# A change to a kernel

A Trainium2 kernel in Tile. Each change is traced through the code before it is run; then its result is given, and at the end why.

## The inputs

From the reference program:

~~~python
kernel_name = 'mk_flamingo_gated_d2_seqx_r2_5f9576'
~~~

The reference program's inputs, by name, type and shape:

~~~text
x: float32 [8, 100, 512]
ctx_1024: float32 [8, 722, 512]
mask_BxS2_ik0: int32 [8, 722]
g_xattn: float32 [2]
g_ffn: float32 [2]
L0_xattn_Wq: float32 [512, 512]
L0_xattn_bq: float32 [512]
L0_xattn_Wk: float32 [512, 512]
L0_xattn_bk: float32 [512]
L0_xattn_Wv: float32 [512, 512]
L0_xattn_bv: float32 [512]
L0_ffn_w1_w: float32 [2048, 512]
L0_ffn_w1_s: float32 [2048]
L0_ffn_w2_w: float32 [2048, 512]
L0_ffn_w2_s: float32 [2048]
L0_ffn_h1_w: float32 [2048, 2048]
L0_ffn_h1_s: float32 [2048]
L0_ffn_h2_w: float32 [2048, 2048]
L0_ffn_h2_s: float32 [2048]
L0_ffn_w3_w: float32 [512, 2048]
L0_ffn_w3_s: float32 [512]
L1_xattn_Wq: float32 [512, 512]
L1_xattn_bq: float32 [512]
L1_xattn_Wk: float32 [512, 512]
L1_xattn_bk: float32 [512]
L1_xattn_Wv: float32 [512, 512]
L1_xattn_bv: float32 [512]
L1_xattn_Wo: float32 [512, 512]
L1_xattn_bo: float32 [512]
L1_ffn_w_gate: float32 [2048, 512]
L1_ffn_w_up: float32 [2048, 512]
L1_ffn_w_down: float32 [512, 2048]
~~~

## The kernel

This version passes the check below. Parts that the changes do not touch are left out, as marked.

~~~python
import math
from contextlib import ExitStack
import concourse.bass as bass
import concourse.tile as tile
from concourse import mybir
from concourse._compat import with_exitstack
from concourse.masks import make_identity
F32 = mybir.dt.float32
F32R = mybir.dt.float32r
BF16 = mybir.dt.bfloat16
FP8 = mybir.dt.float8e4
I32 = mybir.dt.int32
U16 = mybir.dt.uint16
AF = mybir.ActivationFunctionType
ALU = mybir.AluOpType
AX = mybir.AxisListType
PSUM = bass.MemoryType.PSUM
ET = mybir.EngineType
ORDERED = {ET.PE, ET.DVE, ET.Activation, ET.Pool, ET.SP}
B, S, D = 8, 100, 512
SK = 722
H, W = 16, 32
T = B * S
P = 128
KC = D // P
HID = 2048
HC = HID // P
HALF = SK // 2
NK = 6
PARTS = ([(0, 384), (384, 338)], [(0, 362), (362, 360)])
SPLIT_PARTS = [(0, 242), (242, 240), (482, 240)]
KEYS = (
# ... lines 33 to 35 left out
TH, BH = T // 2, B // 2
EPS = 1e-5
MASK_C = 10000.0
MAGIC = 12582912.0
LOWEST = -3.0e38
HIGH = 1.0 - 2.0**-13
LEAP = 4096.0
BY_TANH = range(B - 3)
MM = 1.0 / 600
def flow(tc: tile.TileContext, a: dict, out: bass.AP, verdict):
    nc = tc.nc
    short = verdict is not None
    top = ExitStack()
    top.enter_context(tc.manual_schedule(engines=ORDERED))
    def pool(es, name, bufs=1, side="left", **kw):
        name = name if short else name + "_all"
        return es.enter_context(
            tc.tile_pool(name=name, bufs=bufs, side=side, reuse_waits="tile", **kw)
        )
    const = pool(top, "const")
    small = pool(top, "small", 4)
    rows = pool(top, "rows", 2)
    kv_even = pool(top, "kv_even")
    wts = pool(top, "wts")
    xts = pool(top, "xts")
    ps_sc = pool(top, "ps_sc", 4, space=PSUM)
    ps_p = pool(top, "ps_p", 2, space=PSUM)
    ps_t = pool(top, "ps_t", 2, space=PSUM)
    rooms = {}
    def load(name, shape, tag, home=const, src=None):
        t = home.tile(shape, F32, tag=tag, name=tag)
        nc.sync.dma_start(t, a[name] if src is None else src)
        return t
    def room(shape, name, dtype=F32):
        return wts.tile(shape, dtype, tag="w", name=name, bufs=3)
    def more_room(shape, name, dtype=F32):
        return rooms["more"].tile(shape, dtype, tag="w", name=name)
    def half_room(shape, name, dtype=F32):
        return wts.tile(shape, dtype, tag="half", name=name, bufs=2)
    def weights(src, shape, name):
        t = room(shape, name)
        nc.sync.dma_start(t, src)
        return t
    def in_halves(src, name):
        chunks = []
        for h in range(2):
            t = half_room([P, KC // 2, D], name)
            nc.sync.dma_start(t, src[:, h * KC // 2 : (h + 1) * KC // 2, :])
            chunks += [t[:, c, :] for c in range(KC // 2)]
        return chunks
    def four(tag, dtype=F32):
        return [xts.tile([P, TH], dtype, tag=f"{tag}{c}", name=f"{tag}{c}") for c in range(KC)]
    state = {"fill": iter(()), "owed": 0.0, "pace": 1.0, "spare": iter(())}
    def take(us):
        state["owed"] += us * state["pace"]
        while state["owed"] > 0:
            spent = next(state["fill"], None)
            if spent is None:
                state["owed"] = 0.0
                return
            state["owed"] -= spent
    def refill(made, pace=1.0):
        state["fill"] = made
        state["pace"] = pace
        state["owed"] = 0.0
    mv = const.tile([S, B, 2], F32, tag="mv", name="mv")
    def ln_stats(b):
        st = small.tile([S, 6], F32, tag="st", name="st")
        nc.vector.bn_stats(st, x[:, b, :])
        nc.vector.bn_aggr(mv[:, b, :], st)
    def ln_root(b0, b1, by_scalar=False):
        n = b1 - b0
        v = small.tile([S, n], F32, tag="ln_v", name="ln_v")
        nc.vector.tensor_scalar_add(v, mv[:, b0:b1, 1], EPS)
        r = small.tile([S, n], F32, tag="ln_r", name="ln_r")
        if by_scalar:
            nc.scalar.activation(r, v, AF.Sqrt)
            nc.vector.reciprocal(r, r)
        else:
            nc.gpsimd.tensor_tensor(r, v, root[:, :n], ALU.pow)
        return v, r
    def ln_rstd(v, r):
        n = v.shape[1]
        u = small.tile([S, n], F32, tag="ln_u", name="ln_u")
        nc.vector.tensor_mul(u, r, r)
        nc.vector.tensor_mul(u, u, v)
        nc.vector.tensor_scalar(u, u, -0.5, 1.5, ALU.mult, ALU.add)
        rstd = small.tile([S, n], F32, tag="ln_rstd", name="ln_rstd")
        nc.vector.tensor_mul(rstd, r, u)
        return rstd
    def ln_apply(dst, b, rstd):
        nc.vector.tensor_scalar(dst, x[:, b, :], mv[:, b, 0:1], rstd, ALU.subtract, ALU.mult)
    def ln_turned(h, by_scalar):
        rstd = ln_rstd(*ln_root(h * BH, (h + 1) * BH, by_scalar))
        def normal(i):
            xn = rows.tile([S, D], F32, tag="row", name="xn")
            ln_apply(xn, h * BH + i, rstd[:, i : i + 1])
            return xn
        xn = normal(0)
        yield None, None
        for i in range(BH):
            pt = ps_t.tile([P, KC, S], F32, tag="pst", name="ps_xn")
# ... lines 138 to 143 left out
    def load_ctx(i, part, beside=None):
        k0, kn = PARTS[i // B][part]
        t = rooms["ctx"].tile([P, KC, PARTS[0][0][1]], F32, tag="ctxT", name=f"ctxT{i}_{part}")
        if beside is None:
            nc.sync.dma_start(t[:, :, :kn], a["ctxT"][i % B][:, :, k0 : k0 + kn])
        else:
            for c in range(KC):
                nc.sync.dma_start(beside[0][:, c, :], beside[1][:, c, :])
                nc.sync.dma_start(t[:, c, :kn], a["ctxT"][i % B][:, c, k0 : k0 + kn])
        ctx_tiles[i, part] = t
    def split_ctx(i, part, idle=False):
        k0, kn = SPLIT_PARTS[part]
        sets = [
            rooms["ctx"].tile([P, KC, SPLIT_PARTS[0][1]], F32R, tag=t, name=t, bufs=2)
# ... lines 158 to 160 left out
        for half in range(2):
            cs = slice(half * KC // 2, (half + 1) * KC // 2)
            raw = rooms["ctx"].tile([P, KC // 2, SPLIT_PARTS[0][1]], F32, tag="ctx_raw", name="ctx_raw")
# ... lines 164 to 175 left out
        ctx_tiles[i, part] = sets
    def split_weights(src, rooms3, name, by_vector=True):
        raws = []
        for half in range(2):
            raw = half_room([P, KC // 2, D], name)
            nc.sync.dma_start(raw, src[:, half * KC // 2 : (half + 1) * KC // 2, :])
            raws.append(raw)
        sets = []
        yield sets
        halves = [slice(half * KC // 2, (half + 1) * KC // 2) for half in range(2)]
        sets += [home([P, KC, D], f"{name}_{t}", F32R) for home, t in zip(rooms3, "gm")]
        g, m = sets
        for cs, raw in zip(halves, raws):
# ... lines 189 to 217 left out
    def projections(i, wk, wv, bk, more):
        home = rooms["kv_odd"] if i % 2 else kv_even
        layer = i // B
        kT = home.tile([P, KC, SK], F32, tag="kT", name=f"kT{i}")
        v = [home.tile([P, NK, D // 2], F32, tag=f"v{h}", name=f"v{h}_{i}") for h in range(2)]
        if more and not layer:
            load_ctx(i + 1, 0)
        def make_split():
            for part, (k0, kn) in enumerate(SPLIT_PARTS):
# ... lines 227 to 231 left out
                for oc in range(KC):
                    ps = ps_p.tile([P, 512], F32, tag="ps", name="ps_k")
# ... lines 234 to 243 left out
                for half in range(2):
                    cols = slice(half * 256, (half + 1) * 256)
                    for kc, (r0, rn) in enumerate(KEYS[1]):
                        if not k0 <= r0 < k0 + kn:
                            continue
                        ps = ps_p.tile([P, 512], F32, tag="ps", name="ps_v")
# ... lines 250 to 257 left out
        def make():
            for part, (k0, kn) in enumerate(PARTS[layer]):
# ... lines 260 to 266 left out
                for oc, c in order:
                    if c == 0:
                        sums[oc] = home.tile([P, 512], F32, tag=tag, name="ps_k")
# ... lines 270 to 285 left out
                for kc, (r0, rn) in enumerate(KEYS[layer]):
                    if not k0 <= r0 < k0 + kn:
                        continue
                    ps = ps_p.tile([P, 512], F32, tag="ps", name="ps_v")
# ... lines 290 to 304 left out
    def queries(h, wq, bq, xT, dst, by_scalar=False):
# ... lines 306 to 313 left out
        for oc in range(KC):
            ps = ps_t.tile([P, 512], F32, tag="pst", name="ps_q")
# ... lines 316 to 327 left out
    def turned_room():
        return [
            rooms["pT"].tile([P, TH], F32, tag="pT", name="xT", bufs=6) for _ in range(KC)
        ]
    def attention(layer, kv, follow, qT, bias_of, between, beyond, wo, bv, bo, pick):
        gate = tg[:S, layer : layer + 1]
        def scores(b, oc, h, kT, bias, ps, m2):
            cols = slice(h * HALF, (h + 1) * HALF)
            q0 = b % BH * S
            sc = []
            for j in range(4):
                rs = slice(j * W, (j + 1) * W)
                t = ps_sc.tile([P, 512], F32, tag="sc", name="sc")
                nc.tensor.matmul(
                    t[:S, :HALF],
                    qT[b // BH][oc][rs, q0 : q0 + S],
                    kT[rs, oc, cols],
                    start=True,
                    stop=True,
                )
                sc.append(t)
            for j in range(4):
                nc.vector.tensor_tensor_reduce(
                    ps[j][:, cols],
                    sc[j][:S, :HALF],
                    bias[:, cols],
                    1.0,
                    LOWEST,
                    ALU.add,
                    ALU.max,
                    m2[:, j, h : h + 1],
                )
        def exponents(oc, ps, m2, sums):
            negm = small.tile([S, 4], F32, tag="negm", name="negm")
            nc.vector.reduce_max(negm, m2, axis=AX.X, negate=True)
            yield
            for j in range(4):
# ... lines 365 to 372 left out
        def turn(ps, c, vector):
            k0, kn = KEYS[layer][c]
            bank = ps_t.tile([P, 512], F32, tag="pst", name="ps_pT")
            pt = bank[:, : 4 * S].rearrange("p (j s) -> p j s", j=4)
            for j in range(4):
                nc.tensor.transpose(pt[:kn, j, :], ps[j][:, k0 : k0 + kn], ident[:S, :S])
            sb = rooms["pT"].tile([P, 4, S], F32, tag="pT", name="pT", bufs=6)
            if vector and c % 2:
                nc.vector.tensor_copy(sb[:kn], pt[:kn])
            else:
                nc.scalar.copy(sb[:kn], pt[:kn])
            return sb, bank[:, 4 * S : 5 * S]
        def values(oc, v, pT, o, oT):
            for c, (k0, kn) in enumerate(KEYS[layer]):
                for j in range(4):
                    cols = slice((4 * oc % 8 + j) * W, (4 * oc % 8 + j + 1) * W)
                    nc.tensor.matmul(
                        o[j * W : (j + 1) * W, :],
                        v[oc // 2][:kn, c, cols],
                        pT[c][:kn, j, :],
                        start=(c == 0),
                        stop=(c == NK - 1),
                    )
            nc.vector.tensor_copy(oT[:, oc, :], o)
        def finish(b, oT, sums):
            rinv = small.tile([S, H], F32, tag="rinv", name="rinv")
            nc.vector.reciprocal(rinv, sums)
            yield
            if wo is None:
                pt = ps_t.tile([P, 512], F32, tag="pst", name="ps_ob")
# ... lines 403 to 405 left out
                t = rows.tile([S, D], F32, tag="row", name="t")
# ... lines 407 to 409 left out
                    rinv.unsqueeze(2).to_broadcast([S, H, W]),
                    ALU.mult,
                )
                nc.vector.tensor_add(t, t, bv)
            else:
                pr = ps_t.tile([P, 512], F32, tag="pst", name="ps_rT")
                nc.tensor.transpose(pr[:H, :S], rinv, ident[:S, :S])
                yield
                rT = small.tile([H, S], F32, tag="rT", name="rT")
                nc.vector.tensor_copy(rT, pr[:H, :S])
                yield
                pt = ps_t.tile([P, KC, S], F32, tag="pst", name="ps_r")
                for c in range(KC):
                    nc.tensor.matmul(pt[:, c, :], pick[c // 2][:, c % 2, :, :], rT, start=True, stop=True)
                yield
                nc.vector.tensor_mul(oT, oT, pt)
                yield
                ps = ps_t.tile([P, 512], F32, tag="pst", name="ps_wo")
                for c in range(KC):
                    nc.tensor.matmul(
                        ps[:S, :], oT[:, c, :], wo[c], start=(c == 0), stop=(c == KC - 1)
                    )
                yield
                t = rows.tile([S, D], F32, tag="row", name="t")
                nc.vector.tensor_add(t, ps[:S, :], bo)
            yield
            nc.vector.scalar_tensor_tensor(x[:, b, :], t, gate, x[:, b, :], ALU.mult, ALU.add)
            ln_stats(b)
        held = None
        exps = ending = iter(())
        def settle():
            b0, oc0, v0, ps0, oT0, sums0 = held
            vector = layer == 0 or b0 < B - 1
            dealt = (0, 4) if vector else (0, 2, 4)
            got = []
            for c in range(NK):
                got.append(turn(ps0, c, vector))
                take(0.74)
                if c in dealt:
                    next(exps, None)
                next(state["spare"], None)
            values(oc0, v0, [g[0] for g in got], got[NK - 2][1], oT0)
            if oc0 < KC - 1:
                return iter(())
            end = finish(b0, oT0, sums0)
            next(end)
            return end
        nxt = kv
        for b in range(B):
            for _ in state["fill"]:
                pass
            kT, v = nxt[:2]
            nxt = follow(b)
            refill(nxt[2], 0.88 if layer and b < B - 1 else 1.0)
            bias = bias_of(b)
            sums = small.tile([S, H], F32, tag="sums", name="sums")
            if layer:
                oT = xts.tile([P, KC, S], F32, tag=f"xc{2 + b % 2}", name="oT")
            else:
                oT = rooms["oT"].tile([P, KC, S], F32, tag="oT", name="oT")
            for oc in range(KC):
                ps = [rooms["p"].tile([S, SK], F32, tag="p", name="p") for _ in range(4)]
                m2 = small.tile([S, 4, 2], F32, tag="m2", name="m2")
                scores(b, oc, 0, kT, bias, ps, m2)
                for i in range(5):
                    next(exps, None)
                    take(0.66)
                    if i:
                        next(ending, None)
                for _ in exps:
                    pass
                scores(b, oc, 1, kT, bias, ps, m2)
                exps = exponents(oc, ps, m2, sums)
                for _ in range(3):
                    take(0.73)
                    next(ending, None)
                for _ in ending:
                    pass
                next(exps)
                between(b, oc)
                if held is not None:
                    ending = settle()
                held = (b, oc, v, ps, oT, sums)
                beyond(b, oc)
        def last():
            for _ in exps:
                yield
            take(1.5)
            for _ in settle():
                yield
        return last()
    WT = F32R if short else F32
    COST = TH / 2400 * (1 if short else 4) + 0.016
    def block(src, shape, name):
        w = room(shape, name, WT)
        nc.gpsimd.dma_start(w, src)
        return w
    def split(two, cols, src):
        if short:
            nc.scalar.copy(two[0][:, cols], src)
            nc.vector.tensor_sub(two[1][:, cols], src, two[0][:, cols].bitcast(F32))
        else:
            nc.scalar.copy(two[0][:, cols], src)
    HI_LO = (("xa", "xc"), ("xb", "xa")) if short else (("xa",), ("xb",))
    def normalised(h, tags, by_scalar=False):
        xs = list(zip(*[four(t, WT) for t in tags]))
        for cols, pt in ln_turned(h, by_scalar):
            if pt is not None:
                for c in range(KC):
                    split(xs[c], cols, pt[:, c, :])
            yield xs
    def product(acc, w, ins):
        for c, two in enumerate(ins):
            for k, part in enumerate(two):
                nc.tensor.matmul(
                    acc[:, :TH],
                    w[:, c, :],
                    part,
                    start=(c == 0 and k == 0),
                    stop=(c == len(ins) - 1 and k == len(two) - 1),
                )
                if (c, k) < (len(ins) - 1, len(two) - 1):
                    yield COST
    def feed_forward(hf, xs, sets, work, hooks):
        everything = slice(0, TH)
        def parts(home, oc):
            tags = ("hi", "lo") if short else ("hi",)
            return [
                home(oc).tile([P, TH], WT, tag=f"{t}{oc}", name=f"{t}{oc}") for t in tags
            ]
        h = []
        for op in range(HC // 2):
            w = block(a["w12"][op], [P, 2, 2, KC, P], "w12")
            next(work[0], None)
            for j in range(2):
                oc = 2 * op + j
                acc = []
                for m in range(2):
                    acc.append(ps_sc.tile([P, 512], F32, tag="sc", name="ps_h"))
                    yield from product(acc[m], w[:, m, j, :, :], xs)
                    if m == 0:
                        g = homes[1, 0].tile([P, TH], F32, tag="g", name="g", bufs=2)
                        nc.scalar.activation(
                            g, acc[0][:, :TH], AF.Silu, scale=scales["w1_s"][:, oc : oc + 1]
                        )
                        yield COST
# ... lines 556 to 559 left out
                split(two, everything, g)
                h.append(two)
                yield COST
        for layer, m in enumerate(("h1", "h2")):
            outs = []
            for oc in range(HC):
                w = block(a[m + "_w"][oc], [P, HC, P], m)
                acc = ps_sc.tile([P, 512], F32, tag="sc", name="ps_h")
                yield from product(acc, w, h)
                g = homes[1, 0].tile([P, TH], F32, tag="g", name="g", bufs=2)
                nc.scalar.activation(
# ... lines 571 to 573 left out
                split(two, everything, g)
                outs.append(two)
                next(work[1 + layer], None)
                yield COST
            h = outs
            for _ in work[1 + layer]:
                pass
        hooks[0]()
        yT = four("xc")
        acc = [ps_sc.tile([P, 512], F32, tag="sc", name="ps_w3") for _ in range(KC)]
        for q in range(HC // KC):
            w = block(a["w3_w"][q], [P, KC, D], "w3")
            if q == HC // KC - 1:
                hooks[1]()
            for oc in range(KC):
                cols = slice(oc * P, (oc + 1) * P)
                for c in range(KC):
                    for k, part in enumerate(h[q * KC + c]):
# ... lines 592 to 596 left out
                        yield COST
                if q == HC // KC - 1:
                    nc.scalar.activation(
                        yT[oc], acc[oc][:, :TH], AF.Identity, scale=s3g[:, oc : oc + 1]
                    )
        hooks[2]()
        for i in range(BH):
            pt = ps_t.tile([P, 512], F32, tag="pst", name="ps_y")
# ... lines 605 to 613 left out
    def inspections():
        blocks = [a["w12"][i].rearrange("p a b c d -> p (a b c d)") for i in range(HC // 2)]
        blocks += [a[m][i].rearrange("p a b -> p (a b)") for m in ("h1_w", "h2_w") for i in range(HC)]
        blocks += [a["w3_w"][i].rearrange("p a b -> p (a b)") for i in range(HC // KC)]
        n = HID // 2
        blocks = [src[:, h * n : (h + 1) * n] for src in blocks for h in range(2)]
        home = rooms["seen"]
        seen = home.tile([P, n], I32, tag="seen", name="seen")
        part = home.tile([P, n], I32, tag="part", name="part")
        nc.gpsimd.memset(seen, 0)
        def fetch(src):
            w = home.tile([P, n], F32, tag="w_seen", name="w_seen", bufs=2)
            nc.gpsimd.dma_start(w, src)
            return w
# ... lines 628 to 636 left out
        worst = small.tile([P, 1], F32, tag="worst", name="worst")
        nc.vector.reduce_max(worst, seen, axis=AX.X)
        yield
        pt = ps_t.tile([P, 512], F32, tag="pst", name="ps_seen")
        nc.tensor.transpose(pt[:1, :P], worst, ident)
        most = small.tile([1, 1], F32, tag="most", name="most")
# ... lines 643 to 646 left out
    NAMES = ("w_gate", "w_up", "w_down")
    def mean_weights():
        for name in NAMES:
            sums = small.tile([P, 8], F32, tag="w_sums", name="w_sums")
            for i in range(8):
                w = half_room([P, HID // 2], name)
                cols = slice(i % 2 * HID // 2, (i % 2 + 1) * HID // 2)
                nc.sync.dma_start(w, a[name][i // 2][:, cols])
                yield
                nc.scalar.activation(w, w, AF.Abs, accum_out=sums[:, i : i + 1])
            yield
            row = small.tile([P, 1], F32, tag="w_row", name="w_row")
            nc.vector.reduce_sum(row, sums, axis=AX.X)
            yield
            tot = ps_t.tile([P, 512], F32, tag="pst", name="ps_mean")
            nc.tensor.matmul(tot[:, 0:1], ones, row, start=True, stop=True)
            mean = const.tile([P, 1], F32, tag=name + "_m", name=name + "_m")
            nc.vector.tensor_scalar(mean, tot[:, 0:1], 1.0 / (D * HID), 1e-5, ALU.mult, ALU.max)
            inv = const.tile([P, 1], F32, tag=name + "_i", name=name + "_i")
            nc.vector.reciprocal(inv, mean)
            quant[name] = mean, inv
        mg, mu, md = (quant[name][0] for name in NAMES)
        k = [const.tile([P, 1], F32, tag=f"q_k{i}", name=f"q_k{i}") for i in range(5)]
# ... lines 670 to 675 left out
    dram = top.enter_context(
        tc.tile_pool(name="dram" if short else "dram_all", bufs=1, space=bass.MemoryType.DRAM)
    )
    def quantise_weights():
        pieces = [(name, i) for name in NAMES for i in range(8)]
        for name in NAMES:
            quant[name] += (dram.tile([P, 4, HID], FP8, tag=name, name=name + "_dram"),)
        def fetch(name, i):
            w = half_room([P, HID // 2], name)
            cols = slice(i % 2 * HID // 2, (i % 2 + 1) * HID // 2)
            nc.sync.dma_start(w, a[name][i // 2][:, cols])
            return w, cols
        ahead = fetch(*pieces[0])
        yield
        for k, (name, i) in enumerate(pieces):
# ... lines 691 to 695 left out
            t = rows.tile([P, HID // 2], FP8, tag="row", name="w_small")
            nc.vector.tensor_scalar(t, w, 1.0, None, ALU.min, saturate=False)
            nc.sync.dma_start(quant[name][2][:, i // 2, cols], t)
            yield
    def fetch_quantised():
        for name in NAMES:
            t = more_room([P, 4, HID], name + "_q", FP8)
            nc.sync.dma_start(t, quant[name][2])
            quant[name] = quant[name][:2] + (t,)
    factors = const.tile([S, B, 3], F32, tag="factors", name="factors")
    turned_rows, roots = {}, {}
    def token_roots(b0, b1):
        v, r = ln_root(b0, b1)
        for b in range(b0, b1):
            roots[b] = v[:, b - b0 : b - b0 + 1], r[:, b - b0 : b - b0 + 1]
    def quantised_token_rows(b):
        k = quant["k"]
        rstd = ln_rstd(*roots[b])
        yield
        xn = rows.tile([S, D], F32, tag="row", name="xn4")
        ln_apply(xn, b, rstd)
        yield
        am = small.tile([S, 1], F32, tag="q_am", name="q_am")
        nc.vector.reduce_max(am, xn, axis=AX.X, apply_absolute_value=True)
        nc.vector.tensor_scalar_max(am, am, 1e-5)
        yield
        s = small.tile([S, 1], F32, tag="q_s", name="q_s")
        nc.vector.reciprocal(s, am)
        nc.vector.tensor_scalar_mul(s, s, 127.0)
        nc.vector.tensor_scalar(xn, xn, s, MAGIC, ALU.mult, ALU.add)
        yield
        xq = rows.tile([S, D], BF16, tag="xq", name="xq", bufs=1)
        nc.vector.tensor_scalar(xq, xn, MAGIC, 127.0, ALU.subtract, ALU.min)
        yield
        f = factors[:, b, :]
        if b in BY_TANH:
            nc.vector.tensor_mul(f[:, 0:1], am, k[0][:S])
            nc.vector.tensor_scalar(f[:, 1:2], am, am, k[1][:S], ALU.mult, ALU.mult)
        else:
            nc.vector.tensor_mul(f[:, 0:1], am, k[3][:S])
            nc.vector.tensor_mul(f[:, 1:2], am, k[4][:S])
        nc.vector.tensor_scalar_mul(f[:, 2:3], f[:, 1:2], 127.0)
        turned_rows[b] = xq
    def turn_token_rows(b):
        xq = turned_rows[b]
        pt = ps_t.tile([P, 8, S], BF16, tag="pst", name="ps_xq")
        for c in range(KC):
            nc.tensor.transpose(pt[:, c, :], xq[:, c * P : (c + 1) * P], ident_bf[:S, :S])
        if b % 2 == 0:
            turned_rows["pair"] = xts.tile([P, 2, KC, S], BF16, tag=f"xb{b // 2}", name="xqT")
        turned_rows[b] = turned_rows["pair"][:, b % 2]
        nc.scalar.copy(turned_rows[b], pt[:, :KC, :])
    def hidden_rows(b):
        xqT = turned_rows[b]
        h = room([S, HID], "hid")
        m4 = small.tile([S, 4], F32, tag="q_m4", name="q_m4")
        for oc in range(HID // 512):
            cols = slice(oc * 512, (oc + 1) * 512)
            acc = []
            for name, home, tag in (("w_gate", ps_sc, "sc"), ("w_up", ps_p, "ps")):
                ps = home.tile([P, 512], F32, tag=tag, name="ps_gu")
                acc.append(ps)
                for c in range(KC):
                    nc.tensor.matmul(
                        ps[:S, :],
                        xqT[:, c, :],
                        quant[name][2][:, c, cols],
                        start=(c == 0),
                        stop=(c == KC - 1),
                    )
                    if c < KC - 1:
                        yield STEP
                if len(acc) == 1:
                    g = rows.tile([S, 512], F32, tag="row", name="g4")
                    func = AF.Tanh if b in BY_TANH else AF.Silu
                    nc.scalar.activation(g, ps[:S, :], func, scale=factors[:, b, 0:1])
                    yield STEP
            if b in BY_TANH:
                nc.vector.scalar_tensor_tensor(g, g, 1.0, acc[0][:S, :], ALU.add, ALU.mult)
            nc.vector.tensor_mul(h[:, cols], g, acc[1][:S, :])
            nc.vector.reduce_max(
                m4[:, oc : oc + 1], h[:, cols], axis=AX.X, apply_absolute_value=True
            )
            yield STEP
        return h, m4
    STEP = D / 2400 + 0.002
    def quantised_hidden(b, h, m4):
        am = small.tile([S, 1], F32, tag="q_am", name="q_am")
        nc.vector.reduce_max(am, m4, axis=AX.X)
        nc.vector.tensor_scalar(am, am, factors[:, b, 1:2], 1e-5, ALU.mult, ALU.max)
        s = small.tile([S, 1], F32, tag="q_s", name="q_s")
        nc.vector.reciprocal(s, am)
        nc.vector.tensor_mul(s, s, factors[:, b, 2:3])
        fd = small.tile([S, 1], F32, tag="fd", name="fd")
        nc.vector.tensor_mul(fd, am, quant["k"][2][:S])
        hq = rooms["q2"].tile([S, HID], BF16, tag="hq", name="hq", bufs=2)
        engine = nc.gpsimd if b < B - 2 else nc.vector
        engine.tensor_scalar(h, h, s, MAGIC, ALU.mult, ALU.add)
        engine.tensor_scalar(hq, h, -MAGIC, 1.0, ALU.add, ALU.mult)
        return hq, fd
    def down_rows(b, hq, fd):
        hqT = rooms["q2"].tile([P, HC, S], BF16, tag="hqT", name="hqT", bufs=2)
        for q in range(2):
            pt = ps_t.tile([P, 8, S], BF16, tag="pst", name="ps_hq")
            for c in range(8):
                k = q * 8 + c
                nc.tensor.transpose(pt[:, c, :], hq[:, k * P : (k + 1) * P], ident_bf[:S, :S])
            nc.scalar.copy(hqT[:, q * 8 : (q + 1) * 8, :], pt)
            yield 0.5
        ps = ps_p.tile([P, 512], F32, tag="ps", name="ps_down")
        for c in range(HC):
            nc.tensor.matmul(
                ps[:S, :],
                hqT[:, c, :],
                quant["w_down"][2][:, c // KC, (c % KC) * D : (c % KC + 1) * D],
                start=(c == 0),
                stop=(c == HC - 1),
            )
            if c < HC - 1:
                yield STEP
        y = rows.tile([S, D], F32, tag="row", name="y4")
        nc.vector.scalar_tensor_tensor(y, ps[:S, :], fd, x[:, b, :], ALU.mult, ALU.add)
        nc.sync.dma_start(out[b], y)
        yield STEP
    def ffn_quantised():
        held = None
        for b in range(B - 1):
            h, m4 = yield from hidden_rows(b)
            now = quantised_hidden(b, h, m4)
            if held is not None:
                yield from down_rows(b - 1, *held)
            held = now
        yield from down_rows(B - 2, *held)
    left, right = ExitStack(), ExitStack()
    if short:
        rooms["seen"] = pool(left, "seen")
    masks = pool(left, "masks", 2)
    rooms["ctx"] = pool(left, "ctx0", 3)
    rooms["kv_odd"] = pool(right, "kv_odd0", side="right")
    rooms["p"] = pool(right, "p0", 8, side="right")
    rooms["pT"] = pool(right, "pT0", side="right")
    rooms["oT"] = pool(right, "oT0", 2, side="right")
    bk = load("L0_bk", [P, KC], "bk0")
    wk = room([P, KC, D], "wk0")
    load_ctx(0, 0, (wk, a["L0_Wk"]))
    wv = weights(a["L0_Wv"], [P, KC, D], "wv0")
    x = const.tile([S, B, D], F32, tag="x", name="x")
# ... lines 843 to 846 left out
    bq = load("L0_bq", [P, KC], "bq0")
    bv = load(None, [S, D], "brow", const, a["L0_bv"].partition_broadcast(S))
    gates = const.tile([P, 4], F32, tag="gates", name="gates")
    nc.sync.dma_start(gates[:, 0:2], a["g_xattn"].partition_broadcast(P))
    nc.sync.dma_start(gates[:, 2:4], a["g_ffn"].partition_broadcast(P))
    ident = const.tile([P, P], F32, tag="ident", name="ident")
    make_identity(nc, ident)
    ident_bf = const.tile([P, P], BF16, tag="ident_bf", name="ident_bf")
    nc.vector.tensor_copy(ident_bf, ident)
    ones = const.tile([P, P], F32, tag="ones", name="ones")
    nc.vector.memset(ones, 1.0)
    zero = const.tile([S, 1], F32, tag="zero", name="zero")
    nc.vector.memset(zero, 0.0)
    root = const.tile([S, BH], F32, tag="root", name="root")
    nc.vector.memset(root, -0.5)
    tg = const.tile([P, 4], F32, tag="tg", name="tg")
    def mask_bias(b):
        mf = masks.tile([S, SK], F32, tag="mask", name="mask")
# ... lines 865 to 872 left out
        mm = small.tile([S, 1], F32, tag="mask_m", name="mask_m")
# ... lines 874 to 877 left out
    biases = {}
    kv = projections(0, wk, wv, bk, True)
    refill(kv[2])
    qT = [four("xa"), four("xb")]
    for b in range(BH):
        ln_stats(b)
    made = queries(0, wq, bq, turned_room(), qT[0])
    next(made)
    take(19.5)
    for i, _ in enumerate(made):
        take(1.1)
        if i >= BH:
            ln_stats(i)
    made = queries(1, wq, bq, turned_room(), qT[1])
    next(made)
    take(2.2)
    for _ in made:
        take(1.1)
    nc.scalar.activation(tg, gates, AF.Tanh)
    for _ in mask_bias(0):
        pass
    wk1 = weights(a["L1_Wk"], [P, KC, D], "wk1")
    bk1 = load("L1_bk", [P, KC], "bk1")
    later = {}
    def follow0(b):
        if b + 1 < B:
            return projections(b + 1, wk, wv, bk, True)
        later["kv"] = projections(B, wk1, later["wv"], bk1, False)
        return later["kv"]
    entering = iter(())
    def between0(b, oc):
        nonlocal entering
        for _ in range(4 if 4 * (b * KC + oc) < 2 * (HC // 2 + 2 * HC + HC // KC) else 0):
            next(inspected, None)
        if (b, oc) in ((B - 1, KC - 3), (B - 1, KC - 2)):
            next(inspected, None)
        if oc == 1 and b + 1 < B:
            state["spare"] = mask_bias(b + 1)
            next(state["spare"])
        if oc == 2:
            for _ in state["spare"]:
                pass
        if (b, oc) == (B - 2, KC - 1):
            later["wv"] = weights(a["L1_Wv"], [P, KC, D], "wv1")
            entering = normalised(0, HI_LO[0])
    def beyond0(b, oc):
        if (b, oc) >= (B - 2, KC - 1):
            later["xs"] = next(entering)
    ending = attention(0, kv, follow0, qT, lambda b: biases[b], between0, beyond0, None, bv, None, None)
    for _ in inspected:
        pass
    for _ in state["fill"]:
        pass
    left.close()
    scales = {k: load(k, [P, HC], k) for k in ("w1_s", "w2_s", "h1_s", "h2_s")}
    s3g = load(None, [P, KC], "s3", const, a["w3_s"].rearrange("o (c p) -> p (o c)", p=P))
    nc.vector.tensor_scalar_mul(s3g, s3g, tg[:, 2:3])
    homes = {(1, 0): pool(left, "hidden1a")}
    def home_1(oc):
        return homes[1, 2 * oc // HC]
    def home_2(oc):
        return homes[2, 0]
    def nothing(*_):
        pass
    def second_tokens():
        for later["xs"] in normalised(1, HI_LO[1], True):
            yield
    means, quantising = mean_weights(), quantise_weights()
    def beside_first():
        for _ in range(HC // 4):
            for n in range(2):
                for _ in range(1 + n):
                    next(means)
                yield
    def beside_hidden():
        for i in range(HC):
            for _ in range(2 if i % 4 == 3 else 1):
                next(means, None)
            yield
    def beside_second():
        tokens = second_tokens()
        for i in range(HC):
            if i % 3 == 0:
                next(tokens, None)
            next(quantising)
            yield
        for _ in tokens:
            pass
# ... lines 966 to 974 left out
    for _ in ending:
# ... lines 976 to 979 left out
    for _ in state["fill"]:
        pass
    second = {}
    def second_queries():
        wq = in_halves(a["L1_Wq"], "wq1")
        bq = load("L1_bq", [P, KC], "bq1")
        second["bq"] = bq
        second["qT"] = [four("xb")]
        made = queries(0, wq, bq, four("xc"), second["qT"][0], True)
        next(made)
        yield
        yield
        yield from made
    def keys_ahead():
        second["wk"] = split_weights(a["L1_Wk"], [more_room] * 3, "wk1")
        next(second["wk"])
        yield
    def make_room():
        left.close()
        rooms["more"] = pool(left, "more", 3)
        rooms["ctx"] = pool(ctx1, "ctx1")
        for sets in second["wk"]:
            second["wk"] = sets
        split_ctx(B + 1, 0, True)
        second["wv"] = split_weights(a["L1_Wv"], [room] * 3, "wv1", False)
        next(second["wv"])
    def make_values():
        next(second["wv"])
    def make_more_room():
        right.close()
        rooms["kv_odd"] = pool(right, "kv_odd1", side="right")
        rooms["p"] = pool(right, "p1", 8, side="right")
        rooms["pT"] = pool(right, "pT1", side="right")
    def end_values():
        for sets in second["wv"]:
            second["wv"] = sets
    def after(*parts):
        for part in parts:
            yield from part
    ctx1 = ExitStack()
    refill(
        feed_forward(
            1,
            later["xs"],
            (home_2, home_1, home_2),
            (quantising, after(quantising, second_queries()), keys_ahead()),
            [make_room, make_values, make_more_room, end_values],
        )
    )
    for _ in state["fill"]:
        pass
    second["wq"] = in_halves(a["L1_Wq"], "wq1")
    wo = []
    bo = load(None, [S, D], "brow", const, a["L1_bo"].partition_broadcast(S))
    pick = []
    def output_bias():
        for g in range(2):
            t = xts.tile([H, 2, 4, W], F32, tag=f"xc{g}", name="pick")
# ... lines 1038 to 1043 left out
            )
            pick.append(t)
        bv = rows.tile([S, D], F32, tag="row", name="bv1")
        nc.sync.dma_start(bv, a["L1_bv"].partition_broadcast(S))
        wo.extend(in_halves(a["L1_Wo"], "wo1"))
        yield
        pt = ps_t.tile([P, KC, S], F32, tag="pst", name="ps_bvT")
        for c in range(KC):
            nc.tensor.transpose(pt[:, c, :], bv[:, c * P : (c + 1) * P], ident[:S, :S])
        bvr = rooms["pT"].tile([P, KC, S], F32, tag="pT", name="bvr", bufs=6)
        nc.vector.tensor_copy(bvr, pt)
        take(0.7)
        ps = ps_t.tile([P, 512], F32, tag="pst", name="ps_bv")
        for c in range(KC):
            nc.tensor.matmul(
                ps[:S, :], bvr[:, c, :], wo[c], start=(c == 0), stop=(c == KC - 1)
            )
        nc.vector.tensor_add(bo, ps[:S, :], bo)
        yield
    def follow1(b):
        if b + 1 < B:
            return projections(B + b + 1, second["wk"], second["wv"], bk1, b + 2 < B)
        ctx1.close()
        rooms["q2"] = pool(left, "q2")
        return None, None, ffn_quantised()
    outputs = output_bias()
    def between1(b, oc):
        if (b, oc) == (0, 0):
            second["qT"].append(four("xa"))
            for _ in queries(1, second["wq"], second["bq"], turned_room(), second["qT"][1], True):
                take(0.7)
        if b == 0 and oc < 2:
            next(outputs)
        if (b, oc) == (B - 2, KC - 1):
            fetch_quantised()
        if (b, oc) in rooting:
            token_roots(*rooting[b, oc])
        for _ in state["spare"]:
            pass
        if (b, oc) in turning:
            turn_token_rows(turning[b, oc] - 1)
        if (b, oc) in rounding:
            state["spare"] = quantised_token_rows(rounding[b, oc])
    rooting = {(3, 3): (0, 3), (4, 1): (3, 4), (5, 1): (4, 5), (6, 1): (5, 6), (7, 1): (6, 7)}
    rounding = {(4, 0): 0, (4, 2): 1, (5, 0): 2, (5, 2): 3, (6, 0): 4, (6, 2): 5, (7, 2): 6}
    turning = {(4, 2): 1, (5, 0): 2, (5, 2): 3, (6, 0): 4, (6, 2): 5, (7, 0): 6, (7, 3): 7}
    ending = attention(
        1,
        later["kv"],
        follow1,
        second["qT"],
        lambda b: zero.to_broadcast([S, SK]),
        between1,
        nothing,
        wo,
        None,
        bo,
        pick,
    )
    for _ in ending:
        take(1.1)
    token_roots(B - 1, B)
    for _ in quantised_token_rows(B - 1):
        take(0.8)
    turn_token_rows(B - 1)
    take(1.2)
    made = hidden_rows(B - 1)
    while True:
        try:
            next(made)
            take(0.1)
        except StopIteration as end:
            h, m4 = end.value
            break
    hq, fd = quantised_hidden(B - 1, h, m4)
    for _ in state["fill"]:
        pass
    for _ in down_rows(B - 1, hq, fd):
        pass
    for es in (left, right, top):
        es.close()
@with_exitstack
def flamingo_gated(ctx: ExitStack, tc: tile.TileContext, a: dict, out: bass.AP):
    nc = tc.nc
    keep = ctx.enter_context(tc.tile_pool(name="verdict", bufs=1))
    verdict = keep.tile([1, 1], I32, tag="verdict", name="verdict")
    flow(tc, a, out, verdict)
    general = nc.values_load(verdict[0:1, 0:1], min_val=0, max_val=1)
    with tc.If(general == 1):
        flow(tc, a, out, None)
def _layout(i):
    import numpy as np
    def square(w):
        return w.T.reshape(KC, P, D).transpose(1, 0, 2)
    def column(v):
        return v.reshape(-1, P).T
    def row(v):
        return v.reshape(1, -1)
    def paired(w):
        return w.reshape(HC // 2, 2, P, KC, P).transpose(0, 4, 1, 3, 2)
    def hidden(w):
        return w.reshape(HC, P, HC, P).transpose(0, 3, 2, 1)
    def back(w):
        return w.T.reshape(HC // KC, KC, P, D).transpose(0, 2, 1, 3)
    r = {
        "x": i["x"].transpose(1, 0, 2),
        "ctxT": i["ctx_1024"].transpose(0, 2, 1).reshape(B, KC, P, SK).transpose(0, 2, 1, 3),
        "mask": i["mask_BxS2_ik0"],
        "g_xattn": row(i["g_xattn"]),
        "g_ffn": row(i["g_ffn"]),
        "w12": np.stack([paired(i["L0_ffn_w1_w"]), paired(i["L0_ffn_w2_w"])], axis=2),
        "h1_w": hidden(i["L0_ffn_h1_w"]),
        "h2_w": hidden(i["L0_ffn_h2_w"]),
        "w3_w": back(i["L0_ffn_w3_w"]),
        "w3_s": row(i["L0_ffn_w3_s"]),
        "L1_Wo": square(i["L1_xattn_Wo"]),
        "L1_bo": row(i["L1_xattn_bo"]),
        "w_gate": i["L1_ffn_w_gate"].T.reshape(KC, P, HID),
        "w_up": i["L1_ffn_w_up"].T.reshape(KC, P, HID),
        "w_down": back(i["L1_ffn_w_down"]).reshape(HC // KC, P, HID),
    }
    for k in ("w1_s", "w2_s", "h1_s", "h2_s"):
        r[k] = column(i["L0_ffn_" + k])
    for layer in ("L0", "L1"):
# ... lines 1168 to 1170 left out
        r[f"{layer}_bk"] = column(i[f"{layer}_xattn_bk"])
        r[f"{layer}_bv"] = row(i[f"{layer}_xattn_bv"])
    return {k: np.ascontiguousarray(v) for k, v in r.items()}
def kernel(**inputs):
    import concourse.bacc as _bacc
    import numpy as np
    from concourse.bass_utils import run_bass_kernel_spmd as _run
    laid = _layout({k: np.asarray(v) for k, v in inputs.items()})
    nc = _bacc.Bacc("TRN2", target_bir_lowering=False, num_devices=1)
    arrays, args = {}, {}
    for name, v in laid.items():
        arrays[f"in_{name}"] = v
        args[name] = nc.dram_tensor(
            f"in_{name}", v.shape, mybir.dt.from_np(v.dtype), kind="ExternalInput"
        ).ap()
    out = nc.dram_tensor("out_0", (B, S, D), F32, kind="ExternalOutput").ap()
    with tile.TileContext(nc) as tc:
        flamingo_gated(tc, args, out)
    r = _run(nc, [arrays], core_ids=[0])
    return r.results[0]["out_0"]
~~~

## The check

Each version is built for the chip and then run in the instruction-level simulator with its race detector on. The run must end, and the outputs must be finite and agree with the reference within bounds. A version can fail by a data race, a semaphore race, a deadlock, NaN or inf, wrong values, a read of memory that it has not written, or a refusal by the build. The simulator fills memory that was never written with NaN and refuses most reads of bytes that still belong to an earlier tile. Tile gives a tile its slot at its first write; tiles of one tag take their slots in the order in which the code first writes them, while other ready work may be reordered; a deadlock over slots is found when the kernel is built.

## Change 1, to the kernel above

~~~diff
--- before.py
+++ after.py
@@ -86,10 +86,22 @@
     def four(tag, dtype=F32):
         return [xts.tile([P, TH], dtype, tag=f"{tag}{c}", name=f"{tag}{c}") for c in range(KC)]
     state = {"fill": iter(()), "owed": 0.0, "pace": 1.0, "spare": iter(())}
-    def take(us):
+    products = []
+    def next_product():
+        while products:
+            spent = next(products[0], None)
+            if spent is not None:
+                return spent
+            products.pop(0)
+        return None
+    def take(us, product=False):
         state["owed"] += us * state["pace"]
         while state["owed"] > 0:
-            spent = next(state["fill"], None)
+            spent = next_product() if product else None
+            if spent is None:
+                spent = next(state["fill"], None)
+            if spent is None:
+                spent = next_product()
             if spent is None:
                 state["owed"] = 0.0
                 return
@@ -416,7 +428,7 @@
                 nc.tensor.transpose(pr[:H, :S], rinv, ident[:S, :S])
                 yield
                 rT = small.tile([H, S], F32, tag="rT", name="rT")
-                nc.vector.tensor_copy(rT, pr[:H, :S])
+                nc.scalar.copy(rT, pr[:H, :S])
                 yield
                 pt = ps_t.tile([P, KC, S], F32, tag="pst", name="ps_r")
                 for c in range(KC):
@@ -429,10 +441,12 @@
                     nc.tensor.matmul(
                         ps[:S, :], oT[:, c, :], wo[c], start=(c == 0), stop=(c == KC - 1)
                     )
-                yield
+                if b < B - 1:
+                    yield
                 t = rows.tile([S, D], F32, tag="row", name="t")
                 nc.vector.tensor_add(t, ps[:S, :], bo)
-            yield
+            if wo is None or b < B - 1:
+                yield
             nc.vector.scalar_tensor_tensor(x[:, b, :], t, gate, x[:, b, :], ALU.mult, ALU.add)
             ln_stats(b)
         held = None
@@ -473,7 +487,7 @@
                 scores(b, oc, 0, kT, bias, ps, m2)
                 for i in range(5):
                     next(exps, None)
-                    take(0.66)
+                    take(0.66, True)
                     if i:
                         next(ending, None)
                 for _ in exps:
@@ -703,6 +717,7 @@
             nc.sync.dma_start(t, quant[name][2])
             quant[name] = quant[name][:2] + (t,)
     factors = const.tile([S, B, 3], F32, tag="factors", name="factors")
+    row_factors = const.tile([S, B], F32, tag="row_factors", name="row_factors")
     turned_rows, roots = {}, {}
     def token_roots(b0, b1):
         v, r = ln_root(b0, b1)
@@ -747,12 +762,15 @@
         nc.scalar.copy(turned_rows[b], pt[:, :KC, :])
     def hidden_rows(b):
         xqT = turned_rows[b]
+        if b == BY_TANH.stop:
+            t = small.tile([S, 1], F32, tag="silu", name="silu")
+            nc.scalar.activation(t, zero, AF.Silu)
         h = room([S, HID], "hid")
         m4 = small.tile([S, 4], F32, tag="q_m4", name="q_m4")
         for oc in range(HID // 512):
             cols = slice(oc * 512, (oc + 1) * 512)
             acc = []
-            for name, home, tag in (("w_gate", ps_sc, "sc"), ("w_up", ps_p, "ps")):
+            for name, home, tag in (("w_gate", ps_sc, "sc"), ("w_up", ps_sc, "sc")):
                 ps = home.tile([P, 512], F32, tag=tag, name="ps_gu")
                 acc.append(ps)
                 for c in range(KC):
@@ -766,7 +784,7 @@
                     if c < KC - 1:
                         yield STEP
                 if len(acc) == 1:
-                    g = rows.tile([S, 512], F32, tag="row", name="g4")
+                    g = rooms["q2"].tile([S, 512], F32, tag="g4", name="g4", bufs=2)
                     func = AF.Tanh if b in BY_TANH else AF.Silu
                     nc.scalar.activation(g, ps[:S, :], func, scale=factors[:, b, 0:1])
                     yield STEP
@@ -786,22 +804,28 @@
         s = small.tile([S, 1], F32, tag="q_s", name="q_s")
         nc.vector.reciprocal(s, am)
         nc.vector.tensor_mul(s, s, factors[:, b, 2:3])
-        fd = small.tile([S, 1], F32, tag="fd", name="fd")
+        fd = row_factors[:, b : b + 1]
         nc.vector.tensor_mul(fd, am, quant["k"][2][:S])
-        hq = rooms["q2"].tile([S, HID], BF16, tag="hq", name="hq", bufs=2)
+        if b < B - 1:
+            hq = rooms["q2"].tile([S, HID], BF16, tag="hq", name="hq", bufs=2)
+        else:
+            hq = kv_even.tile([S, HID], BF16, tag="v0", name="hq_last")
         engine = nc.gpsimd if b < B - 2 else nc.vector
         engine.tensor_scalar(h, h, s, MAGIC, ALU.mult, ALU.add)
         engine.tensor_scalar(hq, h, -MAGIC, 1.0, ALU.add, ALU.mult)
         return hq, fd
-    def down_rows(b, hq, fd):
-        hqT = rooms["q2"].tile([P, HC, S], BF16, tag="hqT", name="hqT", bufs=2)
+    def turn_hidden(b, hq):
+        hqT = rooms["q2"].tile([P, HC, S], BF16, tag="hqT", name="hqT", bufs=4)
         for q in range(2):
             pt = ps_t.tile([P, 8, S], BF16, tag="pst", name="ps_hq")
             for c in range(8):
                 k = q * 8 + c
                 nc.tensor.transpose(pt[:, c, :], hq[:, k * P : (k + 1) * P], ident_bf[:S, :S])
             nc.scalar.copy(hqT[:, q * 8 : (q + 1) * 8, :], pt)
+            turned_rows[b, "hidden"] = hqT
             yield 0.5
+    def down_rows(b, fd):
+        hqT = turned_rows[b, "hidden"]
         ps = ps_p.tile([P, 512], F32, tag="ps", name="ps_down")
         for c in range(HC):
             nc.tensor.matmul(
@@ -820,12 +844,18 @@
     def ffn_quantised():
         held = None
         for b in range(B - 1):
-            h, m4 = yield from hidden_rows(b)
-            now = quantised_hidden(b, h, m4)
-            if held is not None:
-                yield from down_rows(b - 1, *held)
-            held = now
-        yield from down_rows(B - 2, *held)
+            made = hidden_rows(b)
+            for k in range(4 * 8):
+                yield next(made)
+                if k == 23 and held is not None:
+                    yield from turn_hidden(b - 1, held[0])
+                    products.append(down_rows(b - 1, held[1]))
+            try:
+                next(made)
+            except StopIteration as end:
+                h, m4 = end.value
+            held = quantised_hidden(b, h, m4)
+        later["rows"] = held
     left, right = ExitStack(), ExitStack()
     if short:
         rooms["seen"] = pool(left, "seen")
@@ -1104,7 +1134,7 @@
         take(1.1)
     token_roots(B - 1, B)
     for _ in quantised_token_rows(B - 1):
-        take(0.8)
+        take(1.0, True)
     turn_token_rows(B - 1)
     take(1.2)
     made = hidden_rows(B - 1)
@@ -1118,7 +1148,19 @@
     hq, fd = quantised_hidden(B - 1, h, m4)
     for _ in state["fill"]:
         pass
-    for _ in down_rows(B - 1, hq, fd):
+    while next_product() is not None:
+        pass
+    hq6, fd6 = later["rows"]
+    for _ in turn_hidden(B - 2, hq6):
+        pass
+    made = down_rows(B - 2, fd6)
+    for _ in range(HC // 2):
+        next(made)
+    for _ in turn_hidden(B - 1, hq):
+        pass
+    for _ in made:
+        pass
+    for _ in down_rows(B - 1, fd):
         pass
     for es in (left, right, top):
         es.close()
~~~

### Trace

1. Hunks, in order.
- `products`, `next_product`, `take(us, product)`: a queue of generators beside the fill. No memory.
- `rT` copied by ScalarE; PSUM tag `pst` to `small`.
- `finish`: two yields dropped for b = 7 in layer 1.
- Scores loop calls `take(0.66, True)`.
- `row_factors`: const, [S, 8] F32, 32 B.
- `hidden_rows`: a Silu on `zero` at b = 5 (tag `silu`); `w_up` moves from tag `ps` to `sc` (4 banks); `g4` moves from `row` to `q2`, 2 slots.
- `fd` becomes a column of `row_factors`; `hq_last` uses `kv_even` tag `v0`.
- `down_rows` is split into `turn_hidden` (`hqT`, 4 slots) and `down_rows` (tag `ps`).
- `ffn_quantised` drives 32 steps by hand; the tail is reordered.

2. Does the hand count of 32 match `hidden_rows`? Per `oc`: gate gives 3 yields (c = 0..2), the activation 1, up 3, the end 1, so 8. Four `oc` give 32. The 33rd `next(made)` raises StopIteration with `(h, m4)`. At k = 23 the generator stands at the end of `oc` 2. No product is lost, and `h, m4` is bound every trip.

3. Space. `q2` was hq 2×4096 + hqT 2×3200 = 14592 B; it is now 8192 + 4×3200 + 2×2048 = 25088 B. The pools open at that moment, from visible tags padded to 32 B:
- const about 20832 (x 16384, brow 2048, ident 512, ident_bf 256, ones 512, the rest small), the verdict pool's 32 B included; small about 4224; rows 5120.
- kv_even 11552 + 12288 = 23840; wts 3×8192 + 2×4096 = 32768; xts 12×1600 = 19200.
- more 24576; kv_odd1 23840; p1 8×2912 = 23296; pT1 9600.
The sum is 187296. The Trainium skill's SBUF page gives 224 KiB less 16 KiB of scratch, about 208 KiB, which leaves about 25,500. The new `q2` leaves about 450 B. Tags in left-out lines (`mask_bias`, `mean_weights`, `inspections` and others) could take some of that, at 128 B per small tag in `small`. The total is not fully formed; the printed part fits.

4. Can tag `sc` run out? A suspended fill holds at most gate and up. `scores` then first writes four tiles through the two other slots. Matmul j = 2 needs a slot, which `tensor_tensor_reduce` j = 0 frees. That reduce stands on VectorE before the fill's later `scalar_tensor_tensor`, and needs only matmul 0. The queues therefore advance. In the tail, `hidden_rows(7)` and the fill's generator each hold at most two tiles, four in all, and each reads both before asking for another. Four slots suffice.

5. Tag `w` (3 slots) in the tail: `hid` 7 can be taken while 5 or 6 is open. The last readers of an earlier `hid`, the two `engine.tensor_scalar` of `quantised_hidden`, are already issued. At most 5, 6 and 7 live together.

6. `hqT` with 4 slots: does `turn_hidden(5)` need a slot whose readers are issued only later? Per `oc` in b = 7 the takes give 3.3 µs with product and 6.63 without. Down 0 is queued at a fill time near 13 µs, within `oc` 1, and issued mostly in `oc` 2. Down 1 is queued near 21 µs and issued mostly in `oc` 3. The five `take(1.0, True)` finish it and issue much of down 2. `turn_hidden(5)` comes near 52 µs of fill, around the final flush, so `hqT` 1 is spent. `hqT` 4 needs only slot 0. After `while next_product() is not None`, downs 2 to 5 are issued before `turn_hidden(6)` and `(7)`. No cyclic wait arises.

7. `hq` with 2 slots: `hq(b)` reuses the slot of b − 2, whose transposes were issued at k = 23 of token b − 1. `quantised_hidden(7)` can precede the fill's flush, when `hq` 5 may not be turned; it does not use this tag. Its `v0` slot in `kv_even` last belonged to projection 14 (even), read by `values` of b = 6, which `settle` issued by the start of b = 7. It needs 4096 B and the slot has 6144. VectorE writes all [S, 2048] before the transposes read them.

8. Tag `row`, 2 slots: could `xn4`, `t` and `y4` all be live? `t` of b = 6 spans a yield in the (7,1) scores phase; `spare` from (6,2) was drained at (6,3), so no `xn4` exists. `xn4` of token 6 lives during the (7,2) `settle`, whose takes pass no product. The b = 7 `t` is used without a yield. While token 7's `xn4` lives, only one `y4` is added, released by its output DMA. Two slots serve, and `g4` no longer competes.

9. Tag `pst`, 2 slots. `pr` is held over one yield; a `turn_hidden` run there puts `pt` in the other slot and `nc.scalar.copy` frees it before the next. The ScalarE `rT` copy comes after those copies and waits only on an earlier PE transpose. In `settle`, bank 4 is held for `o`, and `pt` uses the other after the copy of turn 5. ScalarE may read PSUM and write fp32 SBUF.

10. Are the reads bound and written? `turned_rows[6]` is made at (7,3). Fill time by then is below 35.3 µs, while `hidden_rows(6)` starts after 41 µs, and products only delay it. `turned_rows[5]` exists at (7,0). `turned_rows[b, "hidden"]` is set before its product is queued. `later["rows"]` is set when the fill is exhausted, before `hq6, fd6` is read. Column b of `row_factors` is written by `quantised_hidden(b)`. A const column avoids a rotating slot being taken while products lag.

11. `finish` for b = 7 still yields after `rinv`, so `next(end)` is legal; `ln_stats(7)` precedes `token_roots(7, 8)`. For b = 6 the yields are unchanged and `ln_stats(6)` precedes (7,1). The Silu of `zero` writes a tile nobody reads, from a memset source.

12. Tag `ps`, 2 slots: products run one at a time and are drained before `made = down_rows(6)`. Eight `next` calls fit its 16 yields. Turning token 7 in between writes other banks, so the open accumulation keeps its bits. The arithmetic per token is unchanged.

13. Weighing: no ordering, value or name fault was found. The likeliest failure is a refusal for space, with about 450 B over before unseen tags. The riskiest new access is `hq_last` in the `v0` slot, closed by b = 7 using projection 15 in `kv_odd` and by the earlier `values(...)` reads. The forecast is a pass.

Verdict before the run: it passes the check (chance of passing: 80 in 100).

### Result

The version passed the check.

## Why change 1 passed

A near version deadlocked:

~~~text
DeadlockException: Deadlock detected!
Tile fd_16903 (needed by I-16904, InstTensorTensor from kernel.py::807) is waiting for a slot of tag 'fd' (without tag= or offset=, a tile's tag is its name) of pool 'small' (bufs=4); all of that tag's slots are held by fd_16358, fd_16529, fd_16753, fd_16839.
Tile ps_down_16942 (needed by I-16943, InstMatmult from kernel.py::830) is waiting for a slot of tag 'ps' of pool 'ps_p' (bufs=2); all of that tag's slots are held by ps_down_16711, ps_down_16922.
If the tiles on a line above must be live at the same time, raise bufs= for their tag or give some of them another tag.
  line 1228, in kernel: with tile.TileContext(nc) as tc:
~~~

From that version to this one:

~~~diff
--- before.py
+++ after.py
@@ -718,4 +718,5 @@
             quant[name] = quant[name][:2] + (t,)
     factors = const.tile([S, B, 3], F32, tag="factors", name="factors")
+    row_factors = const.tile([S, B], F32, tag="row_factors", name="row_factors")
     turned_rows, roots = {}, {}
     def token_roots(b0, b1):
@@ -804,5 +805,5 @@
         nc.vector.reciprocal(s, am)
         nc.vector.tensor_mul(s, s, factors[:, b, 2:3])
-        fd = small.tile([S, 1], F32, tag="fd", name="fd")
+        fd = row_factors[:, b : b + 1]
         nc.vector.tensor_mul(fd, am, quant["k"][2][:S])
         if b < B - 1:
~~~

The weak place is the tail. `quantised_hidden(b)` now produces a factor that `down_rows(b, fd)` reads much later, because `products` lets the down products lag.

The near version took `fd = small.tile([S, 1], F32, tag="fd", name="fd")` from a tag of four slots. The message shows `fd_16903` wanting a fifth while four are held. Likely the five are tokens 3 to 7, with down 3 only partly issued.

A slot frees only after `scalar_tensor_tensor(y, ps[:S, :], fd, ...)`. That instruction stands on VectorE after the blocked `fd` write, and VectorE keeps the written order here. The wait on `ps_down_16942` follows from it: `ps_down_16711` and `ps_down_16922` are likely downs whose VectorE readers sit behind the same write.

The passing version uses `fd = row_factors[:, b : b + 1]`, one const tile with eight columns, so no write waits for a slot. Two `ps` slots then suffice. The kernel before the change was protected by running `down_rows(b - 1, *held)` directly after the next `quantised_hidden`, which kept few factors alive. The slot limit comes from the code and the message.

On a chip. No chip run of this version is shown, and a pass in the simulator leaves that open.

The trace in hindsight. The forecast was right. Step 10 decided it: the const column "avoids a rotating slot being taken while products lag", which is the near version's fault; the trace gave it one sentence and no count.

Step 6 is false in "finish it and issue much of down 2". By the printed paces the five takes give 5 µs: about 0.3 ends down 1, 3.45 is all of down 2, and about 1.25 begins down 3. The four held `fd` slots fit that. Its conclusion on `hqT` stands.

Step 13 named space as the likeliest failure; the pass settles that doubt. Step 3's printed sum recounts to 187296, with about 450 B over. Steps 4 to 9, on slots, are settled for this build.

To carry over. When a change queues consumers to run later, count for each rotating tag how many tiles are written before the oldest one's last reader is issued, and check whether that reader stands behind the next write on the same in-order engine.
